# A change to a kernel

A Trainium2 kernel in raw Bass. Each change is traced through the code before it is run; then its result is given, and at the end why.

## The inputs

From the reference program:

~~~python
kernel_name = 'mk_seq_preln_d1_jaxref_r8_1b1e2f'
_drawn_inputs = setup_inputs
def setup_inputs(seed: int=0):
    np.random.seed(seed)
    _w = jnp.asarray
    def _L0_attn_setup():
        import jax, jax.numpy as jnp
        import numpy as np
        B, T, D = (2, 256, 128)
        H = 16
        HD = D // H
        key = jax.random.key(seed)
        ks = jax.random.split(key, 6)
        s = D ** (-0.5)
        x = jax.random.normal(ks[0], (B, T, D), dtype=jnp.float32)
        Wq = jax.random.normal(ks[1], (D, D), dtype=jnp.float32) * s
        Wk = jax.random.normal(ks[2], (D, D), dtype=jnp.float32) * s
        Wv = jax.random.normal(ks[3], (D, D), dtype=jnp.float32) * s
        Wo = jax.random.normal(ks[4], (D, D), dtype=jnp.float32) * s
        bo = jnp.zeros((D,), dtype=jnp.float32)
        return {'x': x, 'Wq': Wq, 'Wk': Wk, 'Wv': Wv, 'Wo': Wo, 'bo': bo}
    _L0_attn_in = _L0_attn_setup()
    def _L0_ffn_setup():
        import jax, jax.numpy as jnp
        import numpy as np
        TEMPERATURE = 1.0
        TOPK = 2
        key = jax.random.key(seed)
        ks = jax.random.split(key, 6)
        S, B, H, F, E = (256, 4, 128, 512, 8)
        x = jax.random.normal(ks[0], (S, B, H), dtype=jnp.float32)
        gate_w = jax.random.normal(ks[1], (E, H), dtype=jnp.float32) * (1.0 / np.sqrt(H))
        w1 = jax.random.normal(ks[2], (E, H, F), dtype=jnp.float32) * (1.0 / np.sqrt(H))
        b1 = jnp.zeros((E, F), dtype=jnp.float32)
        w2 = jax.random.normal(ks[3], (E, F, H), dtype=jnp.float32) * (1.0 / np.sqrt(F))
        b2 = jnp.zeros((E, H), dtype=jnp.float32)
        return {'x': x, 'gate_w': gate_w, 'w1': w1, 'b1': b1, 'w2': w2, 'b2': b2}
    _L0_ffn_in = _L0_ffn_setup()
    _d = {'L0_attn_x': _L0_attn_in['x'], 'L0_attn_Wq': _L0_attn_in['Wq'], 'L0_attn_Wk': _L0_attn_in['Wk'], 'L0_attn_Wv': _L0_attn_in['Wv'], 'L0_attn_Wo': _L0_attn_in['Wo'], 'L0_attn_bo': _L0_attn_in['bo'], 'L0_ffn_gate_w': _L0_ffn_in['gate_w'], 'L0_ffn_w1': _L0_ffn_in['w1'], 'L0_ffn_b1': _L0_ffn_in['b1'], 'L0_ffn_w2': _L0_ffn_in['w2'], 'L0_ffn_b2': _L0_ffn_in['b2']}
    _x0 = _d['L0_attn_x']
    _d['L0_attn_x'] = jax.random.normal(jax.random.fold_in(jax.random.key(seed), 1), (8, 512, 128), dtype=_x0.dtype)
    del _x0
    return _d
def setup_inputs(seed=0):
    import zlib
    import numpy as np
    out = dict(_drawn_inputs(seed))
    spreads = {'L0_attn_bo': (0.0, 0.1), 'L0_ffn_b1': (0.0, 0.274), 'L0_ffn_b2': (0.0, 0.1)}
    factors = {}
    for name, (base, spread) in spreads.items():
        noise = np.random.default_rng([zlib.crc32(name.encode()), seed]).standard_normal(out[name].shape)
        drawn = base * np.exp(spread * noise) if base else spread * noise
        out[name] = jnp.asarray(drawn.astype(out[name].dtype))
    for name, factor in factors.items():
        out[name] = (out[name] * factor).astype(out[name].dtype)
    return out
~~~

## The kernel

This version passes the check below. Parts that the changes do not touch are left out, as marked.

~~~python
from contextlib import ExitStack
import concourse.bass as bass
from concourse import mybir
F32 = mybir.dt.float32
BF16 = mybir.dt.bfloat16
U32 = mybir.dt.uint32
I32 = mybir.dt.int32
ALU = mybir.AluOpType
ACT = mybir.ActivationFunctionType
AX_X = mybir.AxisListType.X
P = 128
BATCH, T, D = 8, 512, 128
HEADS = 16
HD = D // HEADS
CH = T // P
TILES = BATCH * CH
# ... lines 17 to 29 left out
E, F, TOPK = 8, 512, 2
FC = F // P
KNOWN = 5
SORTED = (KNOWN, BATCH - 1, BATCH)
# ... lines 34 to 36 left out
EMPTY = E * CAP
SLOT_ENDS = tuple((n * T * TOPK + E * (P - 1)) // P for n in SORTED)
NSLOTS = SLOT_ENDS[-1]
FIRST_SLOTS = -(-(KNOWN * T * TOPK - E * (P - 1)) // P)
SLOTS = (FIRST_SLOTS, NSLOTS - FIRST_SLOTS)
ROOT_MAGIC = float(0x5F3759DF)
TOKEN, BEST = D, D + 1
XW = D + 2
YROWS = TILES * P * TOPK
ROUND = 4
AHEAD = 6
DIGITS = ROUND + 3
ROUNDS0 = (0, (SLOTS[0] - DIGITS) // ROUND + 1)
ROUNDS = -(-NSLOTS // ROUND)
TABLE = ROUNDS * ROUND + DIGITS - ROUND
Y_RING = 8
# ... lines 53 to 58 stand in the diff
    | {slot: 2 for slot in range(SLOT_ENDS[1] + 5, NSLOTS)}
STORES = [SLOT_ENDS[0] + 9, SLOT_ENDS[0] + 12, SLOT_ENDS[0] + 15, SLOT_ENDS[0] + 18, SLOT_ENDS[0] + 21]
def late_batch(b):
    return int(b >= KNOWN)
def on_ring_of(tasks, bank):
    return len(range(bank, tasks, RING))
def on_ring(n, end):
    return len(range(n, end, Y_RING))
RING = 3
SCORE_TASKS = (
    [[(3, h, 0)] for h in range(GH)]
    + [[(2, h, 0)] for h in range(GH)]
    + [[(0, h, h * P) for h in range(GH)]]
    + [[(1, h, 0), (1, h + 1, 2 * P)] for h in range(0, GH, 2)]
)
NSCORE = len(SCORE_TASKS)
# ... lines 75 to 80 left out
PT_OF = {(i, h): n * T + c0 for n, task in enumerate(PROB_TASKS) for i, h, c0 in task}
# ... lines 82 to 84 left out
def at_least(eng, sem, n):
    if not isinstance(n, int) or n > 0:
        eng.wait_ge(sem, n)
# ... lines 88 to 92 left out
def layer(nc, x, wq, wk, wv, wo, bo, gate_w, w1, b1, w2, b2, out):
    with ExitStack() as ctx:
# ... lines 95 to 98 left out
        def sem(name):
            return ctx.enter_context(nc.semaphore(name))
        def sems(name, n):
            return [sem(f"{name}{i}") for i in range(n)]
        x_all = sb("x_all", [P, TILES, D])
# ... lines 104 to 151 left out
        xn2 = sb("xn2", [P, TILES, XW])
# ... lines 153 to 167 left out
        rstd2 = sb("rstd2", [P, TILES])
        offset2 = sb("offset2", [P, TILES])
        lg = sb("lg", [P, TILES, E + 1])
        rmax, best2 = sb("rmax", [P, CH]), sb("best2", [P, CH])
        oh = sb("oh", [P, TOPK, CH, E])
        rest, rt, pos = (sb(n, [P, CH, E]) for n in ("rest", "rt", "pos"))
        prod = sb("prod", [P, TOPK, CH, E])
        dstf = sb("dstf", [P, TOPK, CH])
        picks = sb("picks", [P, CH, E], BF16)
        place = sb("place", [P, BATCH, TOPK, CH], I32)
        wgt = sb("wgt", [P, TOPK, TILES])
# ... lines 179 to 198 left out
        yg = [v_all[:, :, :].rearrange("p t d -> p (t d)")[:, b * CH * TOPK * D:(b + 1) * CH * TOPK * D] for b in range(4)] \
            + [PT[:, b * CH * TOPK * D:(b + 1) * CH * TOPK * D] for b in range(4)]
        yg = [v.rearrange("p (t k d) -> p t k d", t=CH, k=TOPK) for v in yg]
# ... lines 202 to 208 left out
        psM = ps("psM", [P, 512])
        ps_v = [psO, psM]
        late = psS[:, 1, :]
        banks = [psT[:, 0, :], psT[:, 1, :], psT[:, 2, :], psS[:, 2, :]]
        xT_bank, q_bank, k_bank, v_bank = (
            (psO[:, :], psT[:, 2, :]), (psT[:, 0, :], psO[:, :]), (psT[:, 1, :], psS[:, 2, :]), (psM[:, :], psS[:, 1, :]))
        x_in, w_in, wo_in, gate_in = sems("x_in", BATCH), sem("w_in"), sem("wo_in"), sem("gate_in")
        wperm, consts, const_step = sem("wperm"), sem("consts"), sem("const_step")
        slots_set, rows_cleared, zeros_set = sem("slots_set"), sem("rows_cleared"), sem("zeros_set")
        ln = sem("ln")
        var_done, std_done = sem("var_done"), sem("std_done")
        xn_ready, xT_ready, xT_copied = sem("xn_ready"), sem("xT_ready"), sem("xT_copied")
        q_ready, q_first, q_rest, q_second, qsplit_done = (
            sem(n) for n in ("q_ready", "q_first", "q_rest", "q_second", "qsplit_done"))
        k_ready, k_first, k_rest, k_second, ksplit_done = (
            sem(n) for n in ("k_ready", "k_first", "k_rest", "k_second", "ksplit_done"))
        v_ready, v_copied = sem("v_ready"), sem("v_copied")
        q_stored, k_stored = sems("q_stored", 2), sems("k_stored", 2)
        xb_done = sem("xb_done")
        qk_loaded, shift_loaded = sems("qk_loaded", GROUPS), sems("shift_loaded", GROUPS)
        v_loaded = sem("v_loaded")
        scores_ready, scores_used = sems("scores_ready", RING), sems("scores_used", RING)
        shift_step, shift_split = sem("shift_step"), sems("shift_split", 2)
        shiftT_ready, shiftT_copied = sem("shiftT_ready"), sem("shiftT_copied")
        prob_ready, prob_done, masked = sems("prob_ready", RING), sems("prob_done", RING), sem("masked")
        pv_first, pv_done = sem("pv_first"), sem("pv_done")
        heads_copied, headsT_ready, rsum_done, normed = (sem(n) for n in ("heads_copied", "headsT_ready", "rsum_done", "normed"))
        attnT_ready, attnT_copied, o_ready, x2_done = (sem(n) for n in ("attnT_ready", "attnT_copied", "o_ready", "x2_done"))
        out_done, pool_turn, sp_turn = sem("out_done"), sem("pool_turn"), sem("sp_turn")
        moe_in, turned_ready, turned_copied = sem("moe_in"), sem("turned_ready"), sem("turned_copied")
        x_score_step, x_scored, scored, scaled = (sem(n) for n in ("x_score_step", "x_scored", "scored", "scaled"))
        pads_set, xs_cleared, filled = sem("pads_set"), sem("xs_cleared"), sem("filled")
        roots_ready, stats_done, moments_done, guess_step, root_step = (
# ... lines 242 to 248 stand in the diff
        results_loaded = sems("results_loaded", BATCH)
        row_found, xs_loaded = sem("row_found"), sems("xs_loaded", ROUND)
        xs_turned, xsT_copied, w1_copied, h_ready, relu_act, relu_dve, y_ready, y_copied = (
            sem(n) for n in ("xs_turned", "xsT_copied", "w1_copied", "h_ready", "relu_act", "relu_dve", "y_ready", "y_copied"))
        y_scattered = sems("y_scattered", Y_RING)
        QK_LOADS = 2 * PARTS * 16
        Q_STORES, K_STORES = GROUPS * 16, 16
        TURNED = E + E * FC + 2 * P
        def rows_of(dst, g, a):
            return dst[PART_ROWS[a]:PART_ROWS[a] + HD * PARTS, g, :, :].rearrange("r h t -> r (h t)")
        def load_k(eng, b, g, parts=range(PARTS)):
            for a in parts:
                eng.dma_start(rows_of(Ks, g, a), k_dram[b, a, g].rearrange("(d h) t -> d (h t)", h=GH).unsqueeze(1)
                              .to_broadcast([HD, PARTS, GH * T])).then_inc(qk_loaded[g], 16)
        def load_q(eng, b, g):
# ... lines 264 to 276 left out
        def _(sp):
            x_v = x.rearrange("b (c p) d -> b p c d", p=P)
            sp.dma_start(x_all[:, 0:CH, :], x_v[0]).then_inc(x_in[0], 16)
            for dst, src in ((wq_sb, wq), (wk_sb, wk), (wv_sb, wv)):
                sp.dma_start(dst[:, 0:D], src).then_inc(w_in, 16)
            for b in range(1, BATCH):
                sp.dma_start(x_all[:, b * CH:(b + 1) * CH, :], x_v[b]).then_inc(x_in[b], 16)
# ... lines 284 to 350 left out
            def load(i):
                n = i % ROUND
                if i == 0:
                    sp.wait_ge(scattered[0], KNOWN * CH * TOPK * 16)
                    sp.wait_ge(routed, 1)
                if i == SLOTS[0]:
                    sp.wait_ge(scattered[1], (BATCH - KNOWN) * CH * TOPK * 16)
# ... lines 358 to 363 left out
            def results_of(b, end):
                for n in range(Y_RING):
                    sp.wait_ge(y_scattered[n], on_ring(n, end) * 16)
                rows = token_y[b * CH * P * TOPK:(b + 1) * CH * P * TOPK, :].rearrange("(t p k) d -> p t (k d)", p=P, k=TOPK)
                sp.dma_start(yg[b].rearrange("p t k d -> p t (k d)"), rows).then_inc(results_loaded[b], 16)
            o_v = out.rearrange("b (c p) d -> b p c d", p=P)
            def store_out(b):
                sp.wait_ge(combined, (b + 1) * CH)
                sp.dma_start(o_v[b], x_all[:, b * CH:(b + 1) * CH, :]).then_inc(out_done, 16)
# ... lines 373 to 394 left out
        def _(pool):
# ... lines 396 to 427 left out
            pool.iota(token2i[:, :], pattern=[[P * TOPK, TILES + 1]], base=0, channel_multiplier=TOPK).then_inc(iotas, 1)
            for i, (pattern, first) in enumerate([([[1, E]], -E), ([[CAP * P, E]], 0), ([[CAP, E]], 0),
                                                  ([[CAP * P, E], [P, CAP - 1]], 0), ([[1, SLOTS[1]]], 0)]):
                pool.iota(ints[:, INT0[i]:INT0[i + 1]], pattern=pattern, base=first, channel_multiplier=0).then_inc(iotas, 1)
# ... lines 432 to 436 left out
            def add_bias(b):
                pool.wait_ge(xn_ready, b + 1)
                own_wait()
                xs = x_all[:, b * CH:(b + 1) * CH, :]
                pool.tensor_tensor(xs, xs, bo_b[:, :].unsqueeze(1).to_broadcast([P, CH, D]), ALU.add).then_inc(xb_done, 1)
            def score_x(b):
# ... lines 443 to 449 left out
                pool.tensor_tensor(x_scores[:, tiles, :], v_all[:, tiles, D:D + E],
                                   std[:, tiles].unsqueeze(2).to_broadcast([P, CH, E]), ALU.mult).then_inc(x_score_step, 1)
# ... lines 452 to 460 left out
            def mask(s, i):
                bank, turn = prob_turn(s, max(n for n, task in enumerate(PROB_TASKS) if i in [piece[0] for piece in task]))
# ... lines 463 to 465 left out
                first = c0 // apart * apart
                square = PT[:, first:first + GH * apart].rearrange("p (h n) -> p h n", h=GH)[:, :, c0 - first:c0 - first + P]
# ... lines 468 to 470 left out
                par = g % 2
                bank, turn = score_turn(s, NSCORE - 1)
                pool.wait_ge(scores_used[bank], turn + 1)
                at_least(pool, shiftT_ready, s - 1)
                own_wait()
                pool.tensor_copy(nparts[:, par, :, 0, :], nmax[:, par, :, :]).then_inc(shift_step, 1)
                pool.wait_ge(shift_step, s * 3 + 1)
                pool.tensor_tensor(nrest[:, par, :, :], nmax[:, par, :, :], nparts[:, par, :, 0, :], ALU.subtract)\
                    .then_inc(shift_step, 1)
                pool.wait_ge(shift_step, s * 3 + 2)
                own_wait()
                pool.tensor_copy(nparts[:, par, :, 1, :], nrest[:, par, :, :]).then_inc(shift_step, 1)
                pool.wait_ge(shift_step, s * 3 + 3)
                pool.tensor_tensor(nparts[:, par, :, 2, :], nrest[:, par, :, :], nparts[:, par, :, 1, :], ALU.subtract)\
                    .then_inc(shift_split[par], 1)
# ... lines 486 to 492 stand in the diff
            def step(b, g, first, last):
                s = b * GROUPS + g
                mask(s, 0)
                if not (first and g == 0) and not (last and g > 0):
                    pool.wait_ge(pv_done, s)
                    pool.wait_ge(v_copied, b + (g + 3) // GROUPS + 1)
                    load_v(b + (g + 3) // GROUPS, (g + 3) % GROUPS)
                if g == 0 and AHEAD_QKV <= b + 1 < BATCH:
                    third_k(b + 1)
                if b >= 2 and g > 0:
                    scatter(b - 2, 2 * g - 1)
                if b >= 3 and g == 0:
                    scatter(b - 3, CH * TOPK - 1)
                mask(s, 1)
                mask(s, 3)
# ... lines 508 to 514 left out
                if b >= 2:
                    scatter(b - 2, 2 * g)
# ... lines 517 to 520 left out
                load_v(0, g)
            third_k(1)
            pool.wait_ge(wo_in, 2 * 16)
            add_bias(0)
            add_bias(1)
            score_x(0)
            score_x(1)
            split_shift(0, 0)
            split_shift(1, 1)
            for b in range(BATCH):
                for g in range(GROUPS):
                    step(b, g, b == 0, b == BATCH - 1)
            def store_y(i):
                pool.wait_ge(y_copied, i + 1)
                pool.indirect_dma_start(
                    out=token_y, out_offset=bass.IndirectOffsetOnAxis(ap=y_row[:, i % (2 * Y_RING):i % (2 * Y_RING) + 1], axis=0),
# ... lines 537 to 546 stand in the diff
        def _(act):
            def own_rows(g):
                act.activation(Ks[96:128, g, :, :], own[96:128, :].unsqueeze(2).to_broadcast([32, GH, T]), ACT.Copy)\
                    .then_inc(slots_set, 1)
            def clear_rows(dst, g):
                rows = dst[0:QK_ROWS, g, :, :].rearrange("p h t -> p (h t)").bitcast(F32)
                act.activation(rows, zeros[0:QK_ROWS, 0:1].to_broadcast([QK_ROWS, GH * T // 2]), ACT.Copy).then_inc(rows_cleared, 1)
            def root(t0, t1, n):
                act.wait_ge(var_done, n)
                act.activation(std[:, t0:t1], lnt[:, 3, t0:t1], ACT.Sqrt).then_inc(std_done, 1)
            def copy_xn(b, bank):
                act.wait_ge(xT_ready, b + 1)
                at_least(act, k_ready, b - 1 if b < AHEAD_QKV else b)
                act.activation(xnT[:, min(b, 1), :], bank, ACT.Copy).then_inc(xT_copied, 1)
            def first_q(b, bank):
                act.wait_ge(q_ready, b + 1)
# ... lines 563 to 578 left out
            def copy_v_scores(b):
                act.wait_ge(v_ready, b + 1)
                for n, bank in enumerate((psO, psM)):
# ... lines 582 to 636 left out
            def copy_shift(s, b, g):
# ... lines 638 to 640 left out
                act.activation(shiftT[:, g % 2, :], psM[0:SHIFTS, 0:T // 2].bitcast(BF16), ACT.Copy)\
# ... lines 642 to 646 left out
            def normalise(b, c):
                t = b * CH + c
                act.wait_ge(roots_ready, b + 1)
                act.activation(xn2[:, t, 0:D], x_all[:, t, :], ACT.Identity, bias=offset2[:, t:t + 1],
                               scale=rstd2[:, t:t + 1]).then_inc(xn2_ready, 1)
# ... lines 652 to 654 left out
            def step(b, g, first, last):
# ... lines 656 to 658 left out
                if not (first and g == 0):
                    copy_heads(s - 1, (g + 3) % GROUPS)
                if not (last and g == GROUPS - 1):
                    before = None if first and g == 0 else b - (1 if g == 0 else 0)
                    copy_shift(s + 1, before, (g + 1) % GROUPS)
                for n in range(2, NPROB):
                    exps(s, n)
                    if (g, n) in NORMALISE and b >= 2:
                        normalise(b - 2, NORMALISE.index((g, n)))
                    if n == 6 and g == 0 and not first:
                        copy_attention(b - 1, psM[:, :])
# ... lines 670 to 688 left out
                act.wait_ge(xs_turned, i + 1)
                at_least(act, h_ready, i - 1)
                act.activation(xsT[:, i % 2, :], psS[:, 0, 0:P], ACT.Copy).then_inc(xsT_copied, 1)
            def copy_w1(i, e):
                at_least(act, h_ready, i - 1)
                act.activation(w1_t[:, i % 2, :], w1_sb[:, bass.ds(e, 1), :].rearrange("p a f -> p (a f)"), ACT.Copy)\
                    .then_inc(w1_copied, 1)
            def relu(i, e):
                act.wait_ge(h_ready, i + 1)
                at_least(act, y_ready, i - 1)
                for c in range(FC // 2):
                    last = act.activation(hT[:, i % 2, c * P:(c + 1) * P], banks[2 * (i % 2)][:, c * P:(c + 1) * P], ACT.Relu,
                                          bias=b1T[:, bass.ds(e * FC + c, 1)])
                last.then_inc(relu_act, 1)
            act.wait_ge(moe_in, (1 + 2 * E) * 16)
# ... lines 704 to 711 stand in the diff
            relu(0, expert_of(0, 0))
            copy_xs(2)
            copy_w1(2, expert_of(2, 0))
            for i in range(NSLOTS):
                if i // ROUND == ROUNDS0[1]:
                    act.wait_ge(routed, 2)
                if i + 1 < NSLOTS:
                    relu(i + 1, expert_of(i + 1, i))
                if i + 3 < NSLOTS:
                    copy_xs(i + 3)
                    copy_w1(i + 3, expert_of(i + 3, i))
                if i == TAIL["copy_attention"]:
                    copy_attention(BATCH - 1, late)
                if 0 <= i - TAIL["normalise"] < 2:
                    for c in range(2):
                        normalise(BATCH - 1, 2 * (i - TAIL["normalise"]) + c)
# ... lines 728 to 730 left out
        def _(pe):
# ... lines 732 to 746 left out
            def make_v_scores(b):
                for c in range(CH):
                    bank, c0 = (psO, psM)[c // 2], c % 2 * (D + E)
# ... lines 750 to 820 left out
            def turn_shift(s, b, g):
                pe.wait_ge(shift_split[g % 2], b * 2 + g // 2 + 1)
                at_least(pe, normed, s - 2)
                for j in range(CH):
                    last = pe.transpose(psM[0:SHIFTS, j * P // 2:(j + 1) * P // 2].bitcast(BF16),
# ... lines 826 to 856 left out
            def step(b, g, first, last):
                s = b * GROUPS + g
                ahead = (s + 2, b + (g + 2) // GROUPS, (g + 2) % GROUPS)
                more = not (last and g >= 2)
                before = not (first and g == 0)
                nxt = not (last and g == GROUPS - 1)
                def sc(*tasks):
                    if more:
                        for a in tasks:
                            scores(*ahead, a)
                def weighed(*blocks):
                    if before:
                        for i in blocks:
                            weigh(s - 1, (g + 3) % GROUPS, i)
                sc(0, 1)
                if before:
                    probs(s, b, g, 0)
                    probs(s, b, g, 1)
                sc(2)
                if g == 1 and not first:
                    pe.wait_ge(x2_done, 2 * b)
                weighed(*KEY_BLOCKS)
                if g == 0 and b >= 2:
                    pe.wait_ge(ranks_kept, b - 1)
                if nxt:
                    turn_shift(s + 1, b + (g + 1) // GROUPS, (g + 1) % GROUPS)
                sc(3)
                if before:
                    probs(s, b, g, 2)
                sc(4, 5)
                probs(s, b, g, 3)
                if before:
                    turn_heads(s - 1, (g + 3) % GROUPS, s + 2 if nxt else s + 1, psM)
                made = b + AHEAD_QKV
                if g == 1 and made < BATCH:
                    make_q(made, psO[:, :])
                if g == 3 and made < BATCH:
                    make_k(made, psO[:, :])
                sc(6)
                probs(s, b, g, 4)
                probs(s, b, g, 5)
                sc(7)
                probs(s, b, g, 6)
                sc(8)
                if g == 0 and not first:
                    turn_attention(b - 1, psM)
                if g == 0 and made < BATCH:
                    if first:
                        pe.wait_ge(turned_copied, 3)
                    turn_xn(made, psO[:, :])
# ... lines 907 to 913 stand in the diff
                probs(s, b, g, 7)
                probs(s, b, g, 8)
                sc(10)
                probs(s, b, g, 9)
                if g == 0 and not first:
                    project(b - 1, 0, psM)
                    if made < BATCH:
                        pe.wait_ge(xT_copied, made + 1)
                    project(b - 1, 1, psO)
            for a in range(NSCORE):
                scores(0, 0, 0, a)
            for a in range(NSCORE):
                scores(1, 0, 1, a)
                if a == 2:
                    turn_shift(0, 0, 0)
                if a == 5:
# ... lines 930 to 955 left out
            def contract(i, e):
                if i == 0:
                    pe.wait_ge(heads_copied, STEPS)
                if i == 1:
                    pe.wait_ge(normed, STEPS - 1)
                    pe.wait_ge(ranks_kept, BATCH - 1)
# ... lines 962 to 995 left out
        def _(dve):
# ... lines 997 to 1001 left out
            def row_stats(t0, t1):
# ... lines 1003 to 1006 left out
                link(dve.tensor_tensor(sq, diff, diff, ALU.mult))
                link(dve.tensor_tensor(both, st[:, :, 2], st[:, :, 5], ALU.add))
                link(dve.tensor_scalar(sq, sq, 0.25, EPS, ALU.mult, ALU.add))
                link(dve.tensor_scalar(m, m, 0.5, None, ALU.mult))
                dve.scalar_tensor_tensor(var, both, 1.0 / D, sq, ALU.mult, ALU.add).then_inc(var_done, 1)
# ... lines 1012 to 1014 left out
            def x_stats(t0, t1):
                for t in range(t0, t1):
                    if t % CH == 0:
                        dve.wait_ge(x_in[t // CH], 16)
                    last = dve.bn_stats(stats[:, t, :], x_all[:, t, :])
                return last
            def first_norm(b, c):
# ... lines 1022 to 1024 left out
                ins = dve.tensor_scalar(xn[:, b % 2, c, :], x_all[:, t, :], mean[:, t:t + 1], rstd[:, t:t + 1], ALU.subtract, ALU.mult)
                if c == CH - 1:
                    ins.then_inc(xn_ready, 1)
            def rest_q(b, bank):
                dve.wait_ge(q_first, b + 1)
                dve.scalar_tensor_tensor(qrest[:, b % 2, :], bank, SCALE, qparts[:, b % 2, 0, :], ALU.mult, ALU.subtract)\
# ... lines 1031 to 1065 left out
            def constants():
# ... lines 1067 to 1069 left out
                dve.tensor_copy(xn2[:, :, TOKEN], token2i[:, 0:TILES])
# ... lines 1071 to 1084 left out
            def norm(s, b, g, bank):
# ... lines 1086 to 1092 left out
                dve.tensor_tensor(dst, o[:, :, :, 0:HD], rsum[:, :, :].unsqueeze(3).to_broadcast([P, CH, GH, HD]),
                                  ALU.mult).then_inc(normed, 1)
            def add_attention(b, half, bank):
# ... lines 1096 to 1102 left out
                dve.tensor_tensor(x_all[:, tiles, :], made[:, :, 0:D], x_all[:, tiles, :], ALU.add).then_inc(x2_done, 1)
            def batch_stats(b, c):
                t = b * CH + c
                dve.wait_ge(x2_done, 2 * (b + 1))
                dve.bn_stats(stats[:, t, :], x_all[:, t, :]).then_inc(stats_done, 1)
            def batch_moments(b):
                dve.wait_ge(stats_done, (b + 1) * CH)
                for t in range(b * CH, (b + 1) * CH):
                    last = dve.bn_aggr(mv[:, t, :], stats[:, t, :])
                last.then_inc(moments_done, 1)
            def guess_roots(b, part):
                if part == 0:
                    dve.wait_ge(moments_done, b + 1)
                    dve.tensor_scalar(var2[:, :], mv[:, b * CH:(b + 1) * CH, 1], EPS, None, ALU.add).then_inc(guess_step, 1)
                if part == 1:
                    dve.wait_ge(guess_step, b * 4 + 1)
                    dve.tensor_scalar(half2[:, :], var2[:, :], -0.5, None, ALU.mult).then_inc(guess_step, 1)
                    dve.tensor_scalar(shifted2[:, :], var2[:, :].bitcast(I32), 1, None, ALU.logical_shift_right)\
                        .then_inc(guess_step, 1)
                if part == 2:
                    dve.wait_ge(guess_step, b * 4 + 3)
                    dve.tensor_scalar(guess2[:, :], shifted2[:, :], -1.0, ROOT_MAGIC, ALU.mult, ALU.add).then_inc(guess_step, 1)
            def refine_roots(b, n, part):
                y = guess2[:, :].bitcast(F32)
                if part == 0:
                    if n == 0:
                        dve.wait_ge(guess_step, (b + 1) * 4)
                    at_least(dve, root_step, (b * 3 + n) * 3)
                    dve.tensor_tensor(square2[:, :], y, y, ALU.mult).then_inc(root_step, 1)
                if part == 1:
                    dve.wait_ge(root_step, (b * 3 + n) * 3 + 1)
                    dve.tensor_tensor(near2[:, :], square2[:, :], half2[:, :], ALU.mult).then_inc(root_step, 1)
                if part == 2:
                    dve.wait_ge(root_step, (b * 3 + n) * 3 + 2)
                    dst = rstd2[:, b * CH:(b + 1) * CH] if n == 2 else y
                    dve.scalar_tensor_tensor(dst, near2[:, :], 1.5, y, ALU.add, ALU.mult).then_inc(root_step, 1)
            def offset_roots(b):
                tiles = slice(b * CH, (b + 1) * CH)
                dve.wait_ge(root_step, (b + 1) * 9)
                dve.scalar_tensor_tensor(offset2[:, tiles], mv[:, tiles, 0], -1.0, rstd2[:, tiles], ALU.mult, ALU.mult)\
                    .then_inc(roots_ready, 1)
# ... lines 1144 to 1147 left out
            def keep_logits(b):
# ... lines 1149 to 1151 left out
                dve.tensor_tensor(scores, raw[:, :, :], wide(rmax[:, :]), ALU.subtract).then_inc(logits_kept, 1)
                dve.wait_ge(logits_kept, b + 1)
            def scale_logits():
                dve.wait_ge(roots_ready, BATCH)
                dve.wait_ge(second_step, 6 * BATCH)
                dve.tensor_tensor(lg[:, :, :], lg[:, :, :], wide(rstd2[:, :], E + 1), ALU.mult).then_inc(scaled, 1)
            def best_expert(b, part):
                scores, best = lg[:, b * CH:(b + 1) * CH, 0:E], xn2[:, b * CH:(b + 1) * CH, BEST]
                if part == 0:
                    dve.scalar_tensor_tensor(rt[:, :, :], scores, 0.0, across(back), ALU.is_equal, ALU.mult).then_inc(best_step, 1)
                if part == 1:
                    dve.wait_ge(best_step, b * 3 + 1)
                    dve.tensor_reduce(best, rt[:, :, :], AX_X, ALU.min).then_inc(best_step, 1)
                if part == 2:
                    dve.wait_ge(best_step, b * 3 + 2)
                    dve.tensor_tensor(oh[:, 0, :, :], across(back), wide(best), ALU.is_equal).then_inc(best_step, 1)
            def second_expert(b, part):
                scores, second = lg[:, b * CH:(b + 1) * CH, 0:E], lg[:, b * CH:(b + 1) * CH, E]
                if part == 0:
                    dve.wait_ge(best_step, (b + 1) * 3)
                else:
                    dve.wait_ge(second_step, b * 6 + part)
                if part == 0:
                    dve.scalar_tensor_tensor(rest[:, :, :], oh[:, 0, :, :], NEG, scores, ALU.mult, ALU.add).then_inc(second_step, 1)
                if part == 1:
                    dve.tensor_reduce(second, rest[:, :, :], AX_X, ALU.max).then_inc(second_step, 1)
                if part == 2:
                    dve.tensor_tensor(rt[:, :, :], rest[:, :, :], wide(second), ALU.is_equal).then_inc(second_step, 1)
                if part == 3:
                    dve.tensor_tensor(rt[:, :, :], rt[:, :, :], across(back), ALU.mult).then_inc(second_step, 1)
                if part == 4:
                    dve.tensor_reduce(best2[:, :], rt[:, :, :], AX_X, ALU.min).then_inc(second_step, 1)
                if part == 5:
                    dve.tensor_tensor(oh[:, 1, :, :], across(back), wide(best2[:, :]), ALU.is_equal).then_inc(second_step, 1)
                if part == 6:
                    at_least(dve, ranks_ready, b)
                    dve.tensor_tensor(picks[:, :, :], oh[:, 0, :, :], oh[:, 1, :, :], ALU.add).then_inc(picks_done, 1)
            def positions(b, bank):
                first = base
                dve.wait_ge(ranks_ready, b + 1)
                link(dve.tensor_tensor(pos[:, :, :], bank[:, 0:CH * E].rearrange("p (c e) -> p c e", e=E), across(first), ALU.add))
                dve.tensor_tensor(first, bank[:, CH * E:(CH + 1) * E], first, ALU.add).then_inc(ranks_kept, 1)
                dve.wait_ge(ranks_kept, b + 1)
            def place_rows(b, part):
                if part == 0:
                    dve.tensor_tensor(prod[:, :, :, :], oh[:, :, :, :],
                                      pos[:, :, :].unsqueeze(1).to_broadcast([P, TOPK, CH, E]), ALU.mult).then_inc(place_step, 1)
                if part == 1:
                    dve.wait_ge(place_step, b * 2 + 1)
                    dve.tensor_reduce(dstf[:, :, :], prod[:, :, :, :], AX_X, ALU.add).then_inc(place_step, 1)
                if part == 2:
                    dve.wait_ge(place_step, b * 2 + 2)
# ... lines 1204 to 1209 stand in the diff
                if part == 0:
                    dve.tensor_tensor(need[:, :, 0:n], wide(base, n), starts[:, :, 1:n + 1], ALU.is_ge).then_inc(full_step, 1)
                if part == 1:
                    dve.tensor_reduce(full[:, :], need[:, :, 0:n], AX_X, ALU.add).then_inc(full_step, 1)
                if part == 2:
                    blocks_of(n, ALU.is_gt).then_inc(full_step, 1)
                if part == 3:
                    dve.tensor_reduce(firsts[:, 1, :], need[:, :, 0:n], AX_X, ALU.add).then_inc(full_step, 1)
            def first_lists():
                dve.wait_ge(full_step, 4)
                link(dve.tensor_scalar(full_gap[:, :], full[:, :], -1.0, float(CAP), ALU.mult, ALU.add))
                link(dve.tensor_tensor_scan(full_ends[:, :], ones_e[:, 0:E], full[:, :], 0.0, ALU.mult, ALU.add))
                link(dve.tensor_tensor(full0[:, :], full_ends[:, :], full[:, :], ALU.subtract))
                link(dve.tensor_scalar(full0[:, :], full0[:, :], float(SLOTS[0]), None, ALU.min))
                link(dve.scalar_tensor_tensor(firsts[:, 0, :], full_ends[:, :], float(SLOTS[0]), full0[:, :], ALU.min, ALU.subtract))
# ... lines 1225 to 1227 left out
            def first_slots():
# ... lines 1229 to 1233 left out
                link(dve.tensor_tensor(seen, seen, across(full_gap[:, :], n), ALU.mult))
# ... lines 1235 to 1239 left out
            def last_lists():
# ... lines 1241 to 1243 left out
                link(dve.tensor_tensor_scan(flat[1], ones_e[:, :], flat[0], 0.0, ALU.mult, ALU.add))
# ... lines 1245 to 1250 left out
            def last_experts():
# ... lines 1252 to 1254 left out
                dve.tensor_scalar(wrapped[:, :], blockf[:, :], float(E), float(-E), ALU.is_ge, ALU.mult)
                link(dve.tensor_scalar(wrapped2[:, :], blockf[:, :], float(2 * E), float(-E), ALU.is_ge, ALU.mult))
# ... lines 1257 to 1259 left out
            def last_slots():
                link(dve.tensor_tensor(past[:, :, :], past[:, :, :], across(gaps[:, :], SLOTS[1]), ALU.mult))
# ... lines 1262 to 1264 left out
            def pack_experts(p):
# ... lines 1266 to 1268 left out
                link(dve.scalar_tensor_tensor(words, digit[-1], float(E), digit[-2], ALU.mult, ALU.add))
                for d in reversed(digit[:-2]):
                    link(dve.scalar_tensor_tensor(words, words, float(E), d, ALU.mult, ALU.add))
                dve.tensor_copy(turns[:, r0:r1], words).then_inc(routed, 1)
            def weights():
# ... lines 1274 to 1276 left out
                link(dve.tensor_tensor(wgt[:, 1, :], lg[:, :, E], wgt[:, 0, :], ALU.mult))
            def step(b, g, first, last):
                s = b * GROUPS + g
                ahead = (s + 2, b + (g + 2) // GROUPS, (g + 2) % GROUPS)
                more = not (last and g >= 2)
                if g == 1 and not first:
                    add_attention(b - 1, 0, psM)
                    add_attention(b - 1, 1, psO)
                for a in range(NSCORE):
                    if more:
                        maxima(*ahead, a)
                    if first and g == 1 and a == 3:
                        constants()
                    if a == 5 and not (first and g == 0):
                        norm(s - 1, b - (1 if g == 0 else 0), (g + 3) % GROUPS, psM[:, :])
                    if g == 1 and not first and 1 <= a <= CH:
# ... lines 1293 to 1299 stand in the diff
                            guess_roots(b - 1, a - 1)
                        if a in (4, 6, 7):
                            best_expert(b - 1, (4, 6, 7).index(a))
                        if a >= 8:
# ... lines 1304 to 1322 stand in the diff
                        if a in (3, 4, 6):
                            refine_roots(b - 2, 2, (3, 4, 6).index(a))
                        if a == 7:
                            offset_roots(b - 2)
                    if g == 0 and b == KNOWN + 1 and a >= NSCORE - 4:
                        known_blocks(a - NSCORE + 4)
                    if b + AHEAD_QKV < BATCH:
                        if g == 0 and 1 <= a <= CH:
                            first_norm(b + AHEAD_QKV, a - 1)
                        if g == 1 and a == 7:
                            rest_q(b + AHEAD_QKV, psO[:, :])
                        if g == 2 and a == 7:
# ... lines 1335 to 1343 stand in the diff
                    maxima(s, 0, s, a)
            for b in range(BATCH):
                for g in range(GROUPS):
                    step(b, g, b == 0, b == BATCH - 1)
            expert_of = expert_reader(dve)
            def relu(i, e):
                dve.wait_ge(h_ready, i + 1)
                at_least(dve, y_ready, i - 1)
                for c in range(FC // 2, FC):
                    c0 = (c - FC // 2) * P
                    last = dve.tensor_scalar(hT[:, i % 2, c * P:(c + 1) * P], banks[2 * (i % 2) + 1][:, c0:c0 + P],
                                             b1T[:, bass.ds(e * FC + c, 1)], 0.0, ALU.add, ALU.max)
                last.then_inc(relu_dve, 1)
            def copy_y(i, e):
                dve.wait_ge(y_ready, i + 1)
                at_least(dve, y_scattered[i % Y_RING], i // Y_RING * 16)
# ... lines 1360 to 1366 left out
            def combine(t):
                b, c = t // CH, t % CH
                dve.wait_ge(results_loaded[b], 16)
                xt = x_all[:, t, :]
                dve.scalar_tensor_tensor(xt, yg[b][:, c, 0, :], wgt[:, 0, t:t + 1], xt, ALU.mult, ALU.add).then_inc(best_added, 1)
                dve.wait_ge(best_added, t + 1)
                dve.scalar_tensor_tensor(xt, yg[b][:, c, 1, :], wgt[:, 1, t:t + 1], xt, ALU.mult, ALU.add).then_inc(combined, 1)
            def tail(i):
# ... lines 1375 to 1386 left out
                if i == TAIL["moments"]:
                    batch_moments(b)
                if i == TAIL["best"]:
                    for part in range(3):
                        best_expert(b, part)
                if i == TAIL["second"]:
                    for part in range(7):
                        second_expert(b, part)
                if i == TAIL["guess"]:
                    for part in range(3):
                        guess_roots(b, part)
                    for part in range(3):
                        refine_roots(b, 0, part)
                if i == TAIL["positions"]:
                    positions(b, late)
                if i == TAIL["refine"]:
                    for n in range(3, 9):
                        refine_roots(b, n // 3, n % 3)
                if i == TAIL["offset"]:
                    offset_roots(b)
                if i == TAIL["place"]:
                    for part in range(3):
                        place_rows(b, part)
# ... lines 1410 to 1448 left out
def kernel(**inputs):
# ... lines 1450 to 1458 left out
    for i, (shape, dtype) in enumerate(_OUTS):
# ... lines 1460 to 1463 left out
~~~

## The check

Each version is built for the chip and then run in the instruction-level simulator with its race detector on. The run must end, and the outputs must be finite and agree with the reference within bounds. A version can fail by a data race, a semaphore race, a deadlock, NaN or inf, wrong values, a read of memory that it has not written, or a refusal by the build. The simulator fills memory that was never written with NaN and refuses most reads of bytes that still belong to an earlier tile.

## Change 1, to the kernel above

~~~diff
--- before.py
+++ after.py
@@ -53,6 +53,7 @@
 TAIL = dict(heads=0, norm=0, sorted6=1, attention=1, copy_attention=1, project=2, add=2,
             stats=4, keep=4, moments=5, best=5, second=6, count=7, guess=7, positions=8, refine=8, offset=9, place=9,
             normalise=10, blocks=11, lists=12, past=13, experts=14, slots=15, pack=16, scale=17, exps=18, weights=19)
+SCATTERS6 = {slot: 4 + number for number, slot in enumerate(range(1, 9, 2))}
 SCATTERS = {slot: number for number, slot in enumerate(range(10, 26, 2))}
 CLEARS = {13: (0,), 14: (1,), 15: (2,), 16: (3,), 17: (4,), 18: (5,), 19: (6, 7)}
 SUMS = {slot: 1 + int(slot % 4 == 3) for slot in range(SLOT_ENDS[0] + 5, SLOT_ENDS[1] + 5)} \
@@ -242,7 +243,7 @@
             sem(n) for n in ("roots_ready", "stats_done", "moments_done", "guess_step", "root_step"))
         best_step, second_step, place_step, full_step = (sem(n) for n in ("best_step", "second_step", "place_step", "full_step"))
         iotas, sort_consts, tokens_set = sem("iotas"), sem("sort_consts"), sem("tokens_set")
-        xn2_ready, logits_kept = sem("xn2_ready"), sem("logits_kept")
+        xn2_ready, xn2_last, logits_kept = sem("xn2_ready"), sem("xn2_last"), sem("logits_kept")
         picks_done, ranks_ready, ranks_kept, placed, routed, exp_done = (
             sem(n) for n in ("picks_done", "ranks_ready", "ranks_kept", "placed", "routed", "exp_done"))
         scattered, combined, best_added = sems("scattered", 2), sem("combined"), sem("best_added")
@@ -486,7 +487,10 @@
             def scatter(b, number):
                 c, k = number // TOPK, number % TOPK
                 pool.wait_ge(placed, b + 1)
-                pool.wait_ge(xn2_ready, b * CH + c + 1)
+                if b == BATCH - 2:
+                    pool.wait_ge(xn2_last, c + 1)
+                else:
+                    pool.wait_ge(xn2_ready, (b if b < BATCH - 2 else b - 1) * CH + c + 1)
                 pool.indirect_dma_start(
                     out=xs_dram, out_offset=bass.IndirectOffsetOnAxis(ap=place[:, b, k, c:c + 1], axis=0),
                     in_=xn2[:, b * CH + c, :], in_offset=None).then_inc(scattered[late_batch(b)], 16)
@@ -537,10 +541,12 @@
                     in_=y_t[:, i % Y_RING, :], in_offset=None, bounds_check=YROWS - 1, oob_is_err=False)\
                     .then_inc(y_scattered[i % Y_RING], 16)
             scatter(BATCH - 3, CH * TOPK - 1)
-            for number in range(CH * TOPK):
+            for number in range(CH * TOPK - len(SCATTERS6)):
                 scatter(BATCH - 2, number)
             for i in range(NSLOTS):
                 store_y(i)
+                if i in SCATTERS6:
+                    scatter(BATCH - 2, SCATTERS6[i])
                 if i in SCATTERS:
                     scatter(BATCH - 1, SCATTERS[i])
         @block.scalar
@@ -704,8 +710,6 @@
             act.wait_ge(routed, 1)
             for i in range(2):
                 copy_w1(i, expert_of(i, 0))
-            for c in range(CH):
-                normalise(BATCH - 2, c)
             copy_heads(STEPS - 1, GROUPS - 1)
             for i in range(2):
                 copy_xs(i)
@@ -907,7 +911,7 @@
                 if g == 2 and made < BATCH:
                     pe.wait_ge(normed, s)
                     make_v_scores(made)
-                if g == 3 and not first:
+                if g == (2 if last else 3) and not first:
                     pe.wait_ge(normed, s)
                     count_rows(b - 1, psM)
                 sc(9)
@@ -1204,6 +1208,19 @@
                     dve.tensor_copy(place[:, b, :, :], dstf[:, :, :]).then_inc(placed, 1)
             def blocks_of(n, op):
                 return dve.tensor_tensor(need[:, :, 0:n], wide(base, n), starts[:, :, 0:n], op)
+            def choose(b):
+                batch_moments(b)
+                for part in range(3):
+                    guess_roots(b, part)
+                for part in range(3):
+                    best_expert(b, part)
+                for part in range(7):
+                    second_expert(b, part)
+            def normalise(b, c):
+                t = b * CH + c
+                dve.wait_ge(roots_ready, b + 1)
+                dve.tensor_scalar(xn2[:, t, 0:D], x_all[:, t, :], rstd2[:, t:t + 1], offset2[:, t:t + 1], ALU.mult, ALU.add)\
+                    .then_inc(xn2_last, 1)
             def known_blocks(part):
                 n = FULL_BLOCKS[0]
                 at_least(dve, full_step, part)
@@ -1293,7 +1310,24 @@
                         batch_stats(b - 1, a - 1)
                     if g == 1 and not first and a == 6:
                         keep_logits(b - 1)
-                    if g == 2 and not first:
+                    if g == 2 and last:
+                        if a == 1:
+                            choose(b - 1)
+                        if a == 6:
+                            for n in range(6):
+                                refine_roots(b - 1, n // 3, n % 3)
+                        if a == 7:
+                            positions(b - 1, psM)
+                            for part in range(3):
+                                place_rows(b - 1, part)
+                        if a == 8:
+                            for part in range(3):
+                                refine_roots(b - 1, 2, part)
+                            offset_roots(b - 1)
+                        if a == 9:
+                            for c in range(CH):
+                                normalise(b - 1, c)
+                    if g == 2 and not first and not last:
                         if a == 0:
                             batch_moments(b - 1)
                         if 1 <= a < 4:
@@ -1304,19 +1338,13 @@
                             refine_roots(b - 1, 0, a - 8)
                         if a >= 9:
                             second_expert(b - 1, a - 9)
-                    if g == 3 and not first:
+                    if g == 3 and not first and not last:
                         if a < 5:
                             second_expert(b - 1, a + 2)
                         if 6 <= a < 9:
                             refine_roots(b - 1, 1, a - 6)
                         if a == 9:
                             positions(b - 1, psM)
-                        if last and a == 10:
-                            for part in range(3):
-                                refine_roots(b - 1, 2, part)
-                            offset_roots(b - 1)
-                            for part in range(3):
-                                place_rows(b - 1, part)
                     if g == 0 and b >= 2:
                         if a < 3:
                             place_rows(b - 2, a)
@@ -1335,9 +1363,11 @@
                             third_q(b + AHEAD_QKV)
                         if g == 3 and a == 8:
                             rest_k(b + AHEAD_QKV, psO[:, :])
-                if last and g == 2:
+                if (b, g) == (KNOWN + 1, 2):
                     first_lists()
+                if last and g == 0:
                     first_slots()
+                if last and g == 1:
                     pack_experts(0)
             for s in range(2):
                 for a in range(NSCORE):
~~~

### Trace

1. The diff, in order.
- `SCATTERS6`: slots 1,3,5,7 map to numbers 4..7.
- New semaphore `xn2_last`.
- Pool `scatter`: batch 6 waits on `xn2_last`; batch 7 waits on a shifted `xn2_ready` count.
- Pool tail: four batch-6 scatters up front, four inside the slot loop.
- ACT: the four `normalise(BATCH - 2, c)` calls are removed.
- PE: `count_rows(6, psM)` moves from g=3 to g=2 of the last batch.
- DVE: new `choose` and `normalise`.
- DVE step g=2 of the last batch does all of batch 6's routing, `positions(6, psM)` included; g=3 does none.
- DVE: `first_lists` moves to (6,2), `first_slots` to (7,0), `pack_experts(0)` to (7,1).

2. Scatter counts. `CH * TOPK` is 8, so `range(8 - 4)` issues 0..3 and slots 1,3,5,7 issue 4..7. Each number is issued once. `SCATTERS` ends at slot 24. The load at `i == SLOTS[0]` needs `scattered[1]` at 3*8*16 = 384. `SLOTS[0]` is ceil((5120-1016)/128) = 33, so the scatters at slots up to 24 do not depend on that load. The counts close.

3. `xn2_ready`. ACT normalises batches 0..5 (24 increments), then batch 7. For b=7 the wait is `(b - 1) * CH + c + 1` = 25..28, which matches. For b=5 it is 21..24, as before. For b=6, `xn2_last` rises to 1..4 from one engine, and the scatter of tile c waits for c+1. There is one writer and the order is fixed.

4. DVE `normalise`. It computes `x*rstd2 + offset2` with `offset2 = -mean*rstd2`, the same value as ACT's Identity with scale and bias. Both pointer scalars are fp32 [P,1], which the Trainium skill's Vector engine page allows (two such scalars share a dtype). That page also warns that a same-engine read of a fresh [P,1] value is stale without a semaphore. Here `dve.wait_ge(roots_ready, b + 1)` follows `offset_roots`, which itself waited for `root_step` 63. Both operands are covered. Columns TOKEN and BEST are not written here.

5. `choose(6)` at g=2, a=1. `batch_moments` waits for `stats_done` 28; the stats come at g=1, a=1..4. `guess_roots` waits at 25 and 27, and `refine_roots` at 28, matching four increments a batch. `best_expert` waits 19 and 20; `second_expert` waits 21 and then 37..41; part 6 needs `ranks_ready` 6, from `count_rows(5)` in batch 6. `refine_roots(6, 0, 0)` waits for `root_step` 54, reached by `refine_roots(5, 2, ...)` at (7,0). No wait points at something later.

6. Does the moved count deadlock? At (7,2), s=30. PE waits `normed` 30, which is `norm(29)` at a=5. PE reaches that after `turn_heads(29)`, which `norm(29)` needs. `picks_done` 7 comes at a=1. `positions(6)` at a=7 waits `ranks_ready` 7. The order is norm, count, positions, with no cycle. `more` is false, so no maxima get in between.

7. Who writes psM after `count_rows(6)`? Before the change, batch b-1 was counted at g=3. The next psM writer was `turn_shift` of the following g=0, and its guard is printed: `if g == 0 and b >= 2: pe.wait_ge(ranks_kept, b - 1)`. For batch 6 the guard was in `contract`: `pe.wait_ge(ranks_kept, BATCH - 1)` at i=1. Those are the two printed PE waits on `ranks_kept`.

8. Now the count is at (7,2), and step (7,3) on PE still follows. There s=31, `nxt` is false and `turn_shift` is skipped, but `before` is true, so `turn_heads(30, 2, 32, psM)` writes psM. The previous psM reader is `positions(6, psM)`, which reads `bank[:, 0:CH * E]` and then `bank[:, CH * E:(CH + 1) * E]`, the latter raising `ranks_kept` to 7. Does PE wait for that before `turn_heads(30)`? The printed waits on the way are:
- g=0's `ranks_kept` wait: not in g=3 (at (7,0) it asked only for 6).
- `pe.wait_ge(normed, s)`: now taken only at g=2, with value 30. `norm(29)` runs at a=5, before `positions` at a=7, so it does not cover the read.
- The argument 32 handed to `turn_heads` equals the number of shift turns made, all done by (7,2); it looks like a shift-copy count.

9. Can an indirect path order it? `norm(30)`, the next DVE increment of `normed`, is at a=5 of (7,3) and consumes `turn_heads(30)`, so PE cannot be waiting for it there. ACT's printed work for this step is heads and exps; its `normalise(5)` waits `roots_ready` 6, raised at (7,0). Pool scatters batch 5 on `placed` 6, also raised at (7,0). Maxima for step 31 ran in DVE's step 29. None of these DVE signals comes after `positions(6)`. The body of `turn_heads` and `weigh` is left out; a wait there for `ranks_kept` 7 is not shown, and the old placement of the guards gave no need for one.

10. Consequence. PE's transpose into psM and DVE's read of psM are unordered. The PSUM page of the Trainium skill states that a TensorE write and a VectorE read on one bank and quadrant are not arbitrated and can collide. In time, DVE probably finishes first, since PE still has probs and weighing to do, so values may be right; a race detector looks at ordering, not luck.

11. Moved lists. `known_blocks` runs at (6,0), a=7..10 (NSCORE is 11), giving `full_step` 4, so `first_lists` at (6,2) has its input. `first_slots` and `pack_experts(0)` keep their order after it, and `routed` 1 comes earlier. Whether their scratch buffers share memory with something live is in left-out lines.

12. Removed ACT block. Its `roots_ready` 7 wait goes with it. The reader of its output was the batch-6 scatter, now on `xn2_last`. `contract`'s later wait on `ranks_kept` 7 remains but is too late for `turn_heads(30)`.

13. Weighing. Counts, values and deadlock close. The one place left open is psM between `positions(6)` and `turn_heads(30)` in step (7,3): the count moved a step ahead and its release wait did not. The forecast is a data race on that bank, with some doubt because of the unprinted body of `turn_heads`.

Verdict before the run: it fails with a data race (chance of passing: 30 in 100).

### Result

The version failed with a data race.

~~~text
PsumBankConflict: PSUM bank conflict (core 0): PE WRITE(psM) and the earlier DVE READ(psM) both use PSUM bank 7, partitions 0-31, and nothing orders them: the earlier instruction is DVE instruction #846 and engine PE is only synchronized with DVE instructions through #838.
Prior Instruction I-16210 : DVE TensorTensor wait:S[ln]>=53 out=[dt.float32@cst_set+8:[[318, 128], [1, 8]]] in=[dt.float32@psM_set+32:[[512, 128], [1, 8]], dt.float32@cst_set+8:[[318, 128], [1, 8]]] op=AluOpType.add  update:S[ranks_kept]++1
Current Instruction I-11056 :  PE Matmult wait:S[shiftT_copied]>=32 out=[dt.float32@psM_set:[[512, 128], [1, 128]]] in=[dt.float32@identf_set:[[128, 128], [1, 128]], dt.float32@Os_set:[[1024, 128], [1, 128]]] start_tensor_calc=True stop_tensor_calc=True is_transpose=True tile_size=(128, 128) tile_position=(0, 0) 
~~~

## Trying a fix

Step 8 found it: `positions(6, psM)` is the DVE read that raises `ranks_kept`, and `turn_heads(30)` is the PE transpose waiting for `shiftT_copied` 32. PE needs `ranks_kept` 7 immediately before that call, keeping the earlier count.

~~~diff
--- before.py
+++ after.py
@@ -890,4 +890,6 @@
                 sc(4, 5)
                 probs(s, b, g, 3)
+                if last and g == 3:
+                    pe.wait_ge(ranks_kept, b)
                 if before:
                     turn_heads(s - 1, (g + 3) % GROUPS, s + 2 if nxt else s + 1, psM)
~~~

Batches 0 to 6 raise `ranks_kept` to 7, so `b` = 7 covers both reads by `positions(6)`. That call needs only `count_rows(6)`, which PE issued in step (7,2), so the wait closes no cycle. The remaining risk is a second fault: removing ACT's `normalise(6)` also removed its `roots_ready` wait, and the moved lists may share scratch in lines left out. A pass is more likely than not. Chance of passing: 75 in 100.

The patched version passed the check.

The run confirms the cause and that the wait closes no cycle; the patched version was not run on a chip. The patch cures the fault: PE gives up only a `turn_heads(30)` that could start before `positions(6)` has read psM. By the printed code the same wait could also stand at the place of the printed `ranks_kept` guard, earlier in the step. "That call needs only `count_rows(6)`" names the one wait on PE inside `positions`. In DVE order the call also follows `norm(29)`, which needs `turn_heads(29)`, but PE already waits for `normed` 30 before `count_rows(6)`, so this adds no cycle.

## Why change 1 failed

In the old kernel the same lines were safe: batch 6 was counted at (7,3) after the last `turn_heads` there, and the next guard was `pe.wait_ge(ranks_kept, BATCH - 1)` in `contract`; earlier batches had the g=0 wait.

The deciding rule is in the message and in the Trainium skill's PSUM page: a TensorE write and a VectorE read in one bank and quadrant are not arbitrated. On hardware the read can return wrong data if they overlap, or if the write lands first.

The trace in hindsight. The verdict was right, by the real cause; step 8 decided it and step 9 closed the indirect paths. Step 5 is false in one place: "then 37..41" should be 37..42, because part 6 also takes the `else` branch, `b * 6 + part` = 42, besides waiting for `ranks_ready` 6. Step 8's reading of the 32 as a shift-copy count was a guess over a left-out body, and the message bears it out. Step 9's doubt about a hidden `ranks_kept` wait in `turn_heads` is settled: none orders that transpose. Step 10's remark that DVE probably finishes first was not tested. Step 11's scratch buffers rested on left-out lines; the patched version keeps that move and passed.

To carry over. When a PSUM bank's write and its reader move to an earlier step, list the writers and the other engines' readers of that bank now in between and check that each is ordered after the reader, by a wait on the reader's own semaphore at its new count or by any other chain of waits that starts at the increment of the read or of a later compute instruction or drain of its engine. A guard further on does not cover them.
